# A change to a kernel

A Trainium2 kernel in raw Bass. Each change is traced through the code before it is run; then its result is given, and at the end why.

## The inputs

From the reference program:

~~~python
kernel_name = 'mk_adaln_d2_jaxref_r8_6ee58f'
~~~

The reference program's inputs, by name, type and shape:

~~~text
L0_attn_x_bld: float32 [32, 256, 128]
L0_attn_Wq: float32 [128, 16, 64]
L0_attn_Wkv_down: float32 [128, 32]
L0_attn_Wk_up: float32 [32, 16, 64]
L0_attn_Wv_up: float32 [32, 16, 64]
L0_attn_Wout: float32 [16, 64, 128]
L0_ffn_sg_w: float32 [256, 128]
L0_ffn_su_w: float32 [256, 128]
L0_ffn_sd_w: float32 [128, 256]
L0_ffn_router_w: float32 [8, 128]
L0_ffn_routing_bias: float32 [8]
L0_ffn_wg: float32 [8, 256, 128]
L0_ffn_wu: float32 [8, 256, 128]
L0_ffn_wd: float32 [8, 128, 256]
L0_c: float32 [32, 128]
L0_wmod: float32 [128, 768]
L1_attn_W_z: float32 [128, 128]
L1_attn_W_params: float32 [96, 128]
L1_attn_conv_w: float32 [128, 1, 4]
L1_attn_W_dt: float32 [128, 64]
L1_attn_b_dt: float32 [128]
L1_attn_A_log: float32 [128, 16]
L1_attn_D: float32 [128]
L1_attn_W_out: float32 [128, 128]
L1_ffn_W_r: float32 [128, 128]
L1_ffn_W_k: float32 [128, 128]
L1_ffn_W_v: float32 [128, 128]
L1_ffn_mu_r: float32 [128]
L1_ffn_mu_k: float32 [128]
L1_c: float32 [32, 128]
L1_wmod: float32 [128, 768]
~~~

## The kernel

This version passes the check below. Parts that the changes do not touch are left out, as marked.

~~~python
from contextlib import ExitStack
import concourse.bass as bass
from concourse import mybir
P = 128
SEQ = 256
# ... lines 6 to 12 stand in the diff
PAIRS = HEADS // 2
GROUPS = HEADS // 4
NEXP = 8
NALL = NEXP + 1
NST = 16
RDT = 64
TAPS = 4
# ... lines 20 to 26 left out
AX = mybir.AxisListType.X
ds = bass.ds
SH_A, SC_A, GA, SH_B, SC_B, GB = range(6)
class Shared:
    pass
def constants(nc, ctx, S):
    def sb(name, shape, dt=F32):
        return ctx.enter_context(nc.sbuf_tensor(name, shape, dt))
    S.mod = [sb("mod0", [P, 6, NSEQ + PAD]), sb("mod1", [P, 6, NSEQ + PAD])]
    S.meanw = sb("meanw", [P, P])
    S.center = sb("center", [P, P])
    S.ident = sb("ident", [P, P])
    S.identb = sb("identb", [P, P], BF16)
    S.eps = sb("eps", [P, 1])
    S.spare = sb("spare", [P, 8])
def constants_and_modulation(nc, w, S, loads):
    with ExitStack() as loc:
        def lsb(name, shape, dt=F32):
            return loc.enter_context(nc.sbuf_tensor(name, shape, dt))
# ... lines 46 to 51 left out
        sem = lambda n: loc.enter_context(nc.semaphore(n))
        loaded, silu_done, mod_done, filled, gate_step = map(
            sem, ["loaded", "silu_done", "mod_done", "filled", "gate_step"])
        S.spent_from = loaded.num
        with nc.Block() as block:
            @block.sync
            def _(sp):
                for l in range(2):
                    sp.dma_start(cT[l][:], w[f"c{l}"]).then_inc(loaded, 16)
                    sp.dma_start(wmod[l][:], w[f"wmod{l}"]).then_inc(loaded, 16)
                for sem_loaded, dst, src in loads:
                    sp.dma_start(dst, src).then_inc(sem_loaded, 16)
            @block.scalar
            def _(act):
                act.wait_ge(loaded, 64)
                for l in range(2):
                    nc.scalar.activation(sc[l][:], cT[l][:], ACT.Silu).then_inc(silu_done, 1)
# ... lines 69 to 77 left out
            def _(pool):
# ... lines 79 to 85 left out
                nc.gpsimd.affine_select(out=S.ident[:], in_=S.ident[:], compare_op=ALU.not_equal, fill=1.0,
                                        base=0, pattern=[[-1, P]], channel_multiplier=1).then_inc(filled, 1)
# ... lines 88 to 115 left out
    sb = lambda name, shape: ctx.enter_context(nc.sbuf_tensor(name, shape, F32))
    S.wq = sb("wq", [HD, HEADS, P])
    S.wku = sb("wku", [HD, HEADS, LD])
    S.wvu = sb("wvu", [HD, HEADS, LD])
    S.wo = sb("wo", [HD, HEADS, P])
    S.wlat = sb("wlat", [P, 3, LD])
    return ([(S.wq[:], w["wqT"]), (S.wku[:], w["wkuT"]), (S.wvu[:], w["wvuT"]), (S.wo[:], w["wo"])]
            + [(S.wlat[:, r, :], w["wlat"]) for r in range(3)])
def attention(nc, w, S):
    with ExitStack() as ctx:
        def sb(name, shape, dt=F32):
            return ctx.enter_context(nc.sbuf_tensor(name, shape, dt))
# ... lines 128 to 136 left out
        lnv = sb("lnv", [P, SEQ])
        rstd = sb("rstd", [P, SEQ])
        H = sb("H", [P, 2, SEQ])
# ... lines 140 to 152 left out
        psQ, psC, psM, psY = pb("psQ", 1), pb("psC", 1), pb("psM", 1), pb("psY", 1)
        with ExitStack() as pre:
            sem = lambda n: pre.enter_context(nc.semaphore(n))
# ... lines 156 to 204 left out
        S.spent = range(S.spent_from, nm_out.num + 1)
# ... lines 206 to 208 left out
        mod = S.mod[0]
        with nc.Block() as block:
# ... lines 211 to 217 left out
                def var(n):
                    pe.wait_ge(sq_done, n + 1)
                    nc.tensor.matmul(psM[:, 0:SEQ], S.meanw[:], sq[:], start=True, stop=True).then_inc(var_done, 1)
# ... lines 221 to 383 left out
                def square(n):
                    act.wait_ge(xc_done, n + 1)
                    nc.scalar.activation(sq[:], xc[:], ACT.Square).then_inc(sq_done, 1)
                def inv_std(n):
                    act.wait_ge(var_done, n + 1)
                    nc.scalar.activation(lnv[:], psM[:, 0:SEQ], ACT.Ln, bias=S.eps[:, 0:1]).then_inc(lnv_done, 1)
                    act.wait_ge(lnv_done, n + 1)
                    nc.scalar.activation(rstd[:], lnv[:], ACT.Exp, scale=-0.5).then_inc(rstd_done, 1)
# ... lines 392 to 454 left out
            def _(pool):
                def causal(n, p):
                    pool.wait_ge(exp_done, n * PAIRS + (p + 1 + EXP0))
                    near = prob[:, p % 4, :].rearrange("p (b k q) -> p b k q", b=3, k=2)[:, 0:3:2, :, :]
                    nc.gpsimd.affine_select(out=near, in_=near, compare_op=ALU.is_ge, fill=zero, base=0,
                                            pattern=[[0, 2], [0, 2], [1, P]], channel_multiplier=-1
# ... lines 461 to 466 left out
            def _(dve):
# ... lines 468 to 471 left out
                def normalize(n, par):
# ... lines 473 to 477 left out
                def latent_lo(n, par):
                    dve.wait_ge(lat_hi, n + 1)
                    rows = slice(LD, 2 * LD)
# ... lines 481 to 507 left out
                def residual(n):
                    dve.wait_ge(y_done, n + 1)
                    x = S.X[:, ds(n * SEQ, SEQ)]
                    nc.vector.scalar_tensor_tensor(x, psY[:, 0:SEQ], mod[:, GA, ds(n, 1)], x, ALU.mult, ALU.add
                                                   ).then_inc(x_done, 1)
# ... lines 513 to 532 left out
                def step(n, par, left=2):
# ... lines 534 to 562 left out
MT = 512
NT = TOK // MT
SPT = MT // SEQ
UNITS = 2 * NALL
LEAD = 4
SUB = MT // P
def moe_weights(nc, ctx, w, S):
    sb = lambda name, shape: ctx.enter_context(nc.sbuf_tensor(name, shape, F32))
    S.raw = [sb(n, [P, NALL, 2, P]) for n in ("rawG", "rawU")]
    S.WD = sb("WD", [P, NALL, 2, P])
    S.router = sb("router", [P, NEXP])
    S.rbias = sb("rbias", [P, SUB, NEXP])
# ... lines 575 to 580 left out
CAP = TOK + MT
BLOCKS = 2 * TOK // MT + NEXP
EMPTY = NEXP * CAP
ALLROWS = EMPTY + NEXP * MT
WORK = BLOCKS
SLOT, WEIGHT = P, P + 1
ROWW = P + 2
# ... lines 588 to 590 left out
def moe(nc, w, S):
    rows_in = nc.dram_tensor("rows_in", [ALLROWS, ROWW], F32, kind="Internal").ap()
    rows_out = nc.dram_tensor("rows_out", [OUTROWS, P], F32, kind="Internal").ap()
    with ExitStack() as ctx:
        def sb(name, shape, dt=F32):
            return ctx.enter_context(nc.sbuf_tensor(name, shape, dt))
        raw = S.raw + [S.WD]
        I32 = mybir.dt.int32
        W = sb("W_m", [P, NALL, 3, 2, 2, P], F32R)
        base = sb("base_m", [P, NEXP])
        ends = sb("ends_m", [P, NEXP], I32)
        block_e = sb("block_e", [P, WORK + 4], I32)
        block_r = sb("block_r", [P, WORK + 4], I32)
        with ExitStack() as plan:
            plan_sb = lambda name, shape, dt=F32: plan.enter_context(nc.sbuf_tensor(name, shape, dt))
            T = Shared()
            T.upto = plan_sb("upto", [P, NEXP, NEXP])
            T.limit = plan_sb("limit", [P, NEXP, NT])
            T.jj = plan_sb("jj", [P, WORK + 4])
# ... lines 610 to 624 stand in the diff
        def pb(name, n):
            return ctx.enter_context(nc.psum_tensor(name, [P, n, 512], F32))
        bias = S.rbias
        tri = sb("tri", [P, NEXP, NEXP])
        before = sb("before", [P, P], BF16)
# ... lines 630 to 648 stand in the diff
        pr = sb("pr", [P, SUB, NEXP])
        beats = sb("beats", [P, SUB, NEXP, NEXP])
        ties = sb("ties", [P, SUB, NEXP, NEXP])
        rank = sb("rank", [P, SUB, NEXP])
        mask = sb("mask_m", [P, 2, SUB, NEXP], BF16)
        away = sb("away", [P, 2, SUB, NEXP])
# ... lines 655 to 662 left out
        psX, psM, psT = pb("psX_m", 1), pb("psM_m", 1), pb("psT_m", 2)
        psG, psU, psY = pb("psG_m", 1), pb("psU_m", 1), pb("psY_d", 1)
        psR = pb("psR_m", 1)
        with ExitStack() as pre:
            sem = lambda n: pre.enter_context(nc.semaphore(n))
            high_w, filled = map(sem, ["m_high", "m_filled"])
# ... lines 669 to 675 stand in the diff
                    nc.gpsimd.memset(tri[:], 1.0)
                    nc.gpsimd.memset(T.upto[:], 1.0)
                    nc.gpsimd.memset(before[:], 1.0)
                    nc.gpsimd.memset(every[:], 1.0)
                    for e in range(NEXP):
                        nc.gpsimd.memset(T.off[:, e:e + 1], float(e * CAP))
                    nc.gpsimd.tensor_copy(look[:, 0:P], S.ident[:]).then_inc(filled, 1)
                    pool.wait_ge(filled, 1)
                    nc.gpsimd.tensor_copy(slots[:], number[:])
                    nc.gpsimd.tensor_copy(T.jj[:], T.jint[:])
                    nc.gpsimd.tensor_copy(T.limit[:], T.limint[:])
                    nc.gpsimd.affine_select(out=tri[:], in_=tri[:], compare_op=ALU.is_ge, fill=0.0, base=-1,
                                            pattern=[[1, NEXP], [-1, NEXP]], channel_multiplier=0)
                    nc.gpsimd.affine_select(out=T.upto[:], in_=T.upto[:], compare_op=ALU.is_ge, fill=0.0, base=0,
                                            pattern=[[1, NEXP], [-1, NEXP]], channel_multiplier=0)
                    nc.gpsimd.affine_select(out=before[:], in_=before[:], compare_op=ALU.is_ge, fill=0.0, base=-1,
                                            pattern=[[1, P]], channel_multiplier=-1).then_inc(filled, 1)
                    pool.wait_ge(filled, 2)
                    pool.wait_ge(S.loaded_moe, S.count_moe)
                    nc.gpsimd.tensor_copy(base[:], T.off[:])
                    nc.gpsimd.tensor_copy(look[:, P:], S.router[:])
                @block.scalar
# ... lines 698 to 722 stand in the diff
            @block.tensor
            def _(pe):
                def centered(t, first=False):
                    if not first:
                        pe.wait_ge(xn_done, t)
                    nc.tensor.matmul(psX[:, 0, :], S.center[:], S.X[:, ds(t * MT, MT)], start=True, stop=True
                                     ).then_inc(xc_done, 1)
                def var(t):
                    pe.wait_ge(sq_done, t + 1)
                    nc.tensor.matmul(psM[:, 0, :], S.meanw[:], sq[:], start=True, stop=True).then_inc(var_done, 1)
                def token_rows(t, par, first=False):
                    pe.wait_ge(h_done, t + 1)
# ... lines 735 to 741 left out
                    last.then_inc(tok_done, 1)
                def counts(t, par):
                    pe.wait_ge(route, t * ROUTE + ROUTE)
                    pe.wait_ge(place, t * PLACE + PLACE0)
# ... lines 746 to 756 left out
                def up(t, par, h, first=False):
                    if h == 0:
                        pe.wait_ge(lo_done, t + 1)
                    if not first:
                        pe.wait_ge(t_done, t * 2 + h)
# ... lines 762 to 767 left out
                def down(t, par, first=False):
                    if not first:
                        pe.wait_ge(x_done, t)
                    for h in range(2):
                        pe.wait_ge(tl_done, t * 2 + h + 1)
                        wh, wl = W[:, NEXP, 2, 0, h, :], W[:, NEXP, 2, 1, h, :]
                        nc.tensor.matmul(psY[:, 0, :], wl, th[:, par, h, :], start=(h == 0), stop=False)
# ... lines 775 to 802 stand in the diff
                    act.wait_ge(xc_done, t + 1)
# ... lines 804 to 812 stand in the diff
                        act.wait_ge(sent[at_t], sends * 16 * 2 * SUB)
                    for k in range(2):
                        nc.scalar.copy(HT[:, at_t, k, :, 0:P].rearrange("p (b c) x -> p b c x", b=2),
                                       halves(psT[:, :, 0:2 * (P + NEXP)])[:, :, :, 0:P])
                    nc.scalar.copy(HT[:, at_t, :, :, SLOT], slots[:, ds(t * SUB, SUB), :].rearrange("p s k -> p k s")
                                   ).then_inc(ht_done, 1)
                def exp_logits(t):
                    act.wait_ge(lg_done, t + 1)
                    nc.scalar.activation(elg[:], lg[:], ACT.Exp, scale=-1.0).then_inc(pr_done, 1)
                def high_part(t, par):
                    act.wait_ge(h_done, t + 1)
# ... lines 824 to 872 stand in the diff
                    for s in range(SUB):
                        for k in range(2):
                            nc.gpsimd.indirect_dma_start(
                                rows_in[:, :], bass.IndirectOffsetOnAxis(ap=idx[:, t % 4, k, s:s + 1], axis=0),
                                HT[:, t % 4, k, s, :], None).then_inc(sent[t % 4], 16)
                for i in range(4):
# ... lines 879 to 906 stand in the diff
                    for s in range(SPT):
                        x = S.X[:, ds((t * SPT + s) * SEQ, SEQ)]
                        last = nc.vector.scalar_tensor_tensor(x, psY[:, 0, s * SEQ:(s + 1) * SEQ],
                                                              mod[:, GB, ds(t * SPT + s, 1)], x, ALU.mult, ALU.add)
                    last.then_inc(x_done, 1)
                def add_bias(t, first=False):
# ... lines 913 to 915 left out
                    nc.vector.tensor_tensor(lg[:].rearrange("p (b c) e -> p b c e", b=2),
                                            halves(psT[:, :, 0:2 * (P + NEXP)])[:, :, :, P:],
                                            bias[:].rearrange("p (b c) e -> p b c e", b=2), ALU.add).then_inc(lg_done, 1)
                def choose(t, par):
# ... lines 920 to 922 left out
                    nc.vector.tensor_scalar(elg[:], elg[:], 1.0, None, ALU.add).then_inc(route, 1)
# ... lines 924 to 932 left out
                    nc.vector.tensor_tensor(beats[:], beats[:], ties[:], ALU.add).then_inc(route, 1)
                    dve.wait_ge(route, t * ROUTE + 5)
                    nc.vector.tensor_reduce(rank[:], beats[:], AX, ALU.add).then_inc(route, 1)
# ... lines 936 to 946 left out
                def rows(t, par, at_t):
                    dve.wait_ge(count_done, t + 1)
                    dve.wait_ge(place, t * PLACE + PLACE0)
                    nc.vector.tensor_tensor(at[:], psR[:, 0, 0:SUB * NEXP].rearrange("p (s e) -> p s e", s=SUB),
                                            base[:].unsqueeze(1).broadcast_to(shape4), ALU.add).then_inc(place, 1)
                    dve.wait_ge(place, t * PLACE + PLACE0 + 1)
                    nc.vector.tensor_tensor(base[:], base[:], psR[:, 0, SUB * NEXP:(SUB + 1) * NEXP], ALU.add
                                            ).then_inc(place, 1)
                    nc.vector.tensor_tensor(low[:], at[:], away[:, par, :, :], ALU.add)
                    nc.vector.tensor_tensor(high[:], at[:], away[:, par, :, :], ALU.subtract).then_inc(place, 1)
                    dve.wait_ge(place, t * PLACE + PLACE0 + 3)
                    nc.vector.tensor_reduce(dest[:, 0, :], low[:], AX, ALU.min)
                    nc.vector.tensor_reduce(dest[:, 1, :], high[:], AX, ALU.max).then_inc(place, 1)
                    dve.wait_ge(place, t * PLACE + PLACE0 + 4)
                    dve.wait_ge(ht_done, t + 1)
                    nc.vector.tensor_copy(idx[:, at_t, :, :], dest[:]).then_inc(place, 1)
                    for k in range(2):
                        last = nc.vector.tensor_tensor(hit[:, k, :, :], at[:],
                                                       dest[:, k, :].unsqueeze(2).broadcast_to(shape4), ALU.is_equal)
                    last.then_inc(place, 1)
                    dve.wait_ge(place, t * PLACE + PLACE0 + 6)
                    nc.vector.tensor_tensor(hit[:], hit[:], wt[:, par, :, :].unsqueeze(1).broadcast_to([P, 2, SUB, NEXP]),
                                            ALU.mult).then_inc(place, 1)
# ... lines 970 to 1063 stand in the diff
            return ctx.enter_context(nc.sbuf_tensor(name, shape, dt))
        def pb(name, n):
            return ctx.enter_context(nc.psum_tensor(name, [P, n, 512], F32))
        wgu = sb("wgu", [P, 2, 2, 2, 2, P], F32R)
        wdn = sb("wdn", [P, 2, 2, 2, P], F32R)
        rows = sb("rows_b", [P, 4, SUB, ROWW])
        slot = sb("slot_b", [P, 4, SUB], mybir.dt.int32)
# ... lines 1071 to 1073 left out
        sg = sb("sg_b", [P, 2, MT])
        tt = sb("tt_b", [P, 2, MT])
        th = sb("th_b", [P, 2, 2, MT], F32R)
        tl = sb("tl_b", [P, 2, 2, MT], F32R)
        yc = sb("yc_b", [P, MT])
        yr = sb("yr_b", [P, 2, SUB, P])
        psI, psG, psU, psY, psO = pb("psI", 1), pb("psG", 2), pb("psU", 2), pb("psY_m", 1), pb("psO", 1)
        names = ["in_done", "hi_done", "lo_done", "gu_done", "silu_done", "t_done", "th_done", "tl_done",
                 "down_done", "yc_done", "out_done", "yr_done", "wgu_done", "wdn_done", "slot_done"]
        (in_done, hi_done, lo_done, gu_done, silu_done, t_done, th_done, tl_done,
         down_done, yc_done, out_done, yr_done, wgu_done, wdn_done, slot_done) = [
             ctx.enter_context(nc.semaphore("e_" + n)) for n in names]
        got = [ctx.enter_context(nc.semaphore(f"e_got{i}")) for i in range(4)]
        put = [ctx.enter_context(nc.semaphore(f"e_put{i}")) for i in range(2)]
# ... lines 1088 to 1092 left out
        with nc.Block() as block:
# ... lines 1094 to 1120 left out
            def _(pe):
# ... lines 1122 to 1128 left out
                def up(b, u, h, first=False):
# ... lines 1130 to 1140 left out
                def down(b, u):
# ... lines 1142 to 1223 left out
                def gate_up(b, h, first=False):
                    dve.wait_ge(silu_done, b * 2 + h + 1)
                    if not first:
                        dve.wait_ge(tl_done, b * 2 + h - 1)
                    nc.vector.tensor_tensor(tt[:, h, :], sg[:, h, :], psU[:, h, :], ALU.mult).then_inc(t_done, 1)
                def product_low(b, u, h):
                    dve.wait_ge(th_done, b * 2 + h + 1)
                    nc.vector.tensor_tensor(tl[:, u % 2, h, :], tt[:, h, :], th[:, u % 2, h, :], ALU.subtract
                                            ).then_inc(tl_done, 1)
# ... lines 1233 to 1270 left out
        def sb(name, shape, dt=F32):
            return ctx.enter_context(nc.sbuf_tensor(name, shape, dt))
# ... lines 1273 to 1275 left out
        sum_done, x_done = [ctx.enter_context(nc.semaphore("c_" + n)) for n in ("sum_done", "x_done")]
        took = [ctx.enter_context(nc.semaphore(f"c_took{i}")) for i in range(DEEP)]
        mod = S.mod[0]
        with nc.Block() as block:
            @block.sync
            def _(sp):
                for t in range(NT):
                    if t >= DEEP:
                        sp.wait_ge(sum_done, t - DEEP + 1)
                    sp.dma_start(routed[:, t % DEEP, :, :, :], rows_out[2 * t * MT:2 * (t + 1) * MT, :].rearrange(
                        "(s p k) c -> p s k c", p=P, k=2)).then_inc(took[t % DEEP], 16)
# ... lines 1287 to 1314 left out
    sb = lambda name, shape: ctx.enter_context(nc.sbuf_tensor(name, shape, F32))
    S.wz = sb("wz", [P, P])
    S.wdd = sb("wdd", [P, P])
    S.wc = sb("wc", [P, 8, NST])
    S.wdt = sb("wdt", [P, P])
    S.wout = sb("wout_s", [P, P])
    S.conv = sb("conv", [P, TAPS])
    S.bdt = sb("bdt", [P, 1])
    S.dskip = sb("dskip", [P, 1])
    S.alog = sb("alog", [P, NST])
# ... lines 1325 to 1330 left out
        def sb(name, shape, dt=F32):
            return ctx.enter_context(nc.sbuf_tensor(name, shape, dt))
# ... lines 1333 to 1344 left out
        xn = sb("xn_s", [P, MT])
        sq = sb("sq_s", [P, MT])
        lnv = sb("lnv_s", [P, MT])
        rstd = sb("rstd_s", [P, MT])
        H = sb("H_s", [P, SPT, TAPS - 1 + SEQ])
# ... lines 1350 to 1354 left out
        part = sb("part_s", [P, SPT * ROW])
# ... lines 1356 to 1374 left out
        psX, psM, psC, psY, psD = pb("psX_s", 1), pb("psM_s", 1), pb("psC_s", 2), pb("psY_s", 2), pb("psD_s", 2)
# ... lines 1376 to 1411 left out
                def _(act):
                    act.wait_ge(S.loaded_mamba, S.count_mamba)
                    nc.scalar.activation(ea[:], alog[:], ACT.Exp).then_inc(expd, 1)
# ... lines 1415 to 1417 left out
                    def after(ins):
                        n[0] += 1
                        ins.then_inc(vstep, 1)
                        dve.wait_ge(vstep, n[0])
# ... lines 1422 to 1447 left out
                def _(pe):
                    pe.wait_ge(vstep, 5)
                    nc.tensor.transpose(psM[0:4 * NST, 0, 0:P], cs4[:].rearrange("p r n -> p (r n)"), S.ident[:])
                    nc.tensor.matmul(psX[:, 0, 0:NST], onesq[:], is_small[:], start=True, stop=True).then_inc(made, 1)
# ... lines 1452 to 1464 left out
        mod = S.mod[1]
# ... lines 1466 to 1470 left out
                def centered(t, first=False):
                    if not first:
                        pe.wait_ge(sz_done, t)
                    nc.tensor.matmul(psX[:, 0, :], S.center[:], S.X[:, ds(t * MT, MT)],
                                     start=True, stop=True).then_inc(xc_done, 1)
                def var(t, first=False):
                    pe.wait_ge(sq_done, t + 1)
                    if not first:
                        pe.wait_ge(gd_done, t - 1)
                    nc.tensor.matmul(psM[:, 0, :], S.meanw[:], sq[:], start=True, stop=True).then_inc(var_done, 1)
# ... lines 1481 to 1552 left out
                def square(t):
                    act.wait_ge(xc_done, t + 1)
                    nc.scalar.activation(sq[:], psX[:, 0, :], ACT.Square).then_inc(sq_done, 1)
                def inv_std(t):
                    act.wait_ge(var_done, t + 1)
                    nc.scalar.activation(lnv[:], psM[:, 0, :], ACT.Ln, bias=S.eps[:, 0:1]).then_inc(lnv_done, 1)
                    act.wait_ge(lnv_done, t + 1)
                    nc.scalar.activation(rstd[:], lnv[:], ACT.Exp, scale=-0.5).then_inc(rstd_done, 1)
# ... lines 1561 to 1703 left out
                def normalize(t):
                    dve.wait_ge(rstd_done, t + 1)
                    nc.vector.tensor_tensor(xn[:], psX[:, 0, :], rstd[:], ALU.mult).then_inc(xn_done, 1)
# ... lines 1707 to 1797 left out
    sb = lambda name, shape: ctx.enter_context(nc.sbuf_tensor(name, shape, F32))
    S.wr, S.wk, S.wv = sb("wr_r", [P, P]), sb("wk_r", [P, P]), sb("wv_r", [P, P])
    S.mu = sb("mu", [P, 2])
# ... lines 1801 to 1804 left out
        def sb(name, shape, dt=F32):
            return ctx.enter_context(nc.sbuf_tensor(name, shape, dt))
# ... lines 1807 to 1812 left out
        lnv = sb("lnv_r", [P, MT])
        rstd = sb("rstd_r", [P, MT])
        xn = sb("xn_r", [P, MT])
        H = sb("H_r", [P, SPT, 1 + SEQ])
# ... lines 1817 to 1826 left out
        psX, psM, psR, psK, psV = pb("psX_r", 2), pb("psM_r", 1), pb("psR_r", 2), pb("psK_r", 1), pb("psV_r", 1)
        with nc.Block() as block:
            @block.vector
            def _(dve):
                nc.vector.memset(H[:, :, 0:1], 0.0)
                nc.vector.memset(one[:], 1.0)
                dve.wait_ge(S.loaded_rwkv, S.count_rwkv)
                nc.vector.tensor_scalar(nmu[:], mu[:], -1.0, 1.0, ALU.mult, ALU.add)
# ... lines 1835 to 1841 left out
        mod = S.mod[1]
        with nc.Block() as block:
            @block.sync
            def _(sp):
                with nc.sync.Fori(0, NT) as n:
                    sp.wait_ge(x_done, n + 1)
                    sp.dma_start(S.out[:, ds(n * MT, MT)], S.X[:, ds(n * MT, MT)]).then_inc(stored, 16)
                sp.wait_ge(stored, 16 * NT)
            @block.tensor
            def _(pe):
                def centered(t, par):
                    pe.wait_ge(xn_done, t - 1 + XN0)
                    nc.tensor.matmul(psX[:, par, :], S.center[:], S.X[:, ds(t * MT, MT)],
                                     start=True, stop=True).then_inc(xc_done, 1)
                def var(t):
                    pe.wait_ge(sq_done, t + 1)
                    pe.wait_ge(lnv_done, t + LV0)
                    nc.tensor.matmul(psM[:, 0, :], S.meanw[:], sq[:], start=True, stop=True).then_inc(var_done, 1)
# ... lines 1860 to 1883 left out
                def square(t, par):
                    act.wait_ge(xc_done, t + 1)
                    nc.scalar.activation(sq[:], psX[:, par, :], ACT.Square).then_inc(sq_done, 1)
# ... lines 1887 to 1889 left out
                def inv_std(t):
                    act.wait_ge(lnv_done, t + 1 + LV0)
                    nc.scalar.activation(rstd[:], lnv[:], ACT.Exp, scale=-0.5).then_inc(rstd_done, 1)
# ... lines 1893 to 1950 left out
                def normalize(t, par):
                    dve.wait_ge(rstd_done, t + 1)
                    nc.vector.tensor_tensor(xn[:], psX[:, par, :], rstd[:], ALU.mult).then_inc(xn_done, 1)
# ... lines 1954 to 2001 left out
    S = Shared()
    S.out = out
    sem = lambda name: ctx.enter_context(nc.semaphore(name))
    with ExitStack() as ctx:
        S.X = ctx.enter_context(nc.sbuf_tensor("X", [P, TOK + PAD * SEQ], F32))
        S.loaded_x = [sem("loaded_x0"), sem("loaded_x1")]
        S.loaded_att, S.loaded_moe, S.loaded_mamba, S.loaded_rwkv = map(
            sem, ["loaded_att", "loaded_moe", "loaded_mamba", "loaded_rwkv"])
        moe_loads, mamba_loads, rwkv_loads = (moe_weights(nc, ctx, w, S), mamba_weights(nc, ctx, w, S),
                                              rwkv_weights(nc, ctx, w, S))
        S.count_moe, S.count_mamba, S.count_rwkv = (16 * len(moe_loads), 16 * len(mamba_loads),
                                                    16 * len(rwkv_loads))
# ... lines 2014 to 2033 left out
    down = lambda a: np.ascontiguousarray(np.moveaxis(np.swapaxes(a, -1, -2).reshape(a.shape[:-2] + (2, P, P)), -2, 0))
# ... lines 2035 to 2065 left out
~~~

## The check

Each version is built for the chip and then run in the instruction-level simulator with its race detector on. The run must end, and the outputs must be finite and agree with the reference within bounds. A version can fail by a data race, a semaphore race, a deadlock, NaN or inf, wrong values, a read of memory that it has not written, or a refusal by the build. The simulator fills memory that was never written with NaN and refuses most reads of bytes that still belong to an earlier tile.

## Change 1, to the kernel above

~~~diff
--- before.py
+++ after.py
@@ -6,7 +6,7 @@
 NSEQ = 32
 TOK = NSEQ * SEQ
 FIRST = 4 * SEQ
-PAD = 8
+PAD = 6
 HEADS = 16
 LD = 32
 HD = 64
@@ -610,15 +610,21 @@
             T.jint = plan_sb("jint", [P, WORK + 4], I32)
             T.limint = plan_sb("limint", [P, NEXP, NT], I32)
             T.off = plan_sb("off_m", [P, NEXP])
-            T.zeros = plan_sb("zeros_b", [P, SUB, P])
-            T.tails = plan_sb("tails", [P, 2 * NEXP, SUB, 2])
+            T.tails = plan_sb("tails", [P, NEXP, SUB, ROWW])
+            T.ends_e = plan_sb("ends_e", [P, NEXP, SUB, 2])
+            T.cnt = plan_sb("cnt_b", [P, NEXP])
+            T.more = plan_sb("more", [P, NEXP, NT])
+            T.nb = plan_sb("nb", [P, NEXP])
+            T.cum3 = plan_sb("cum3", [P, NEXP, NEXP])
+            T.cum = plan_sb("cum", [P, NEXP])
+            T.past = plan_sb("past", [P, WORK + 4, NEXP])
+            T.ej, T.skip, T.rj, T.part = [plan_sb(n, [P, WORK + 4]) for n in ("ej", "skip_b", "rj", "part_b")]
             T.spill = plan_sb("spill", [P, 2 * NEXP, SUB], I32)
             T.cleared = plan.enter_context(nc.semaphore("b_cleared"))
-            dispatch(nc, w, S, rows_in, raw, W, base, T)
-            plan_blocks(nc, S, rows_in, base, ends, block_e, block_r, T)
+            dispatch(nc, w, S, rows_in, raw, W, base, ends, block_e, block_r, T)
         expert_blocks(nc, S, rows_in, rows_out, W, block_e, block_r)
     combine(nc, S, rows_out)
-def dispatch(nc, w, S, rows_in, raw, W, base, T):
+def dispatch(nc, w, S, rows_in, raw, W, base, ends, block_e, block_r, T):
     with ExitStack() as ctx:
         def sb(name, shape, dt=F32):
             return ctx.enter_context(nc.sbuf_tensor(name, shape, dt))
@@ -630,19 +636,17 @@
         every = sb("every", [P, P], BF16)
         look = sb("look", [P, P + NEXP])
         sq = sb("sq_m", [P, MT])
-        lnv = sb("lnv_m", [P, MT])
         rstd = sb("rstd_m", [P, MT])
-        xn = sb("xn_m", [P, MT])
         H = sb("H_m", [P, 2, MT])
         Hh = sb("Hh_m", [P, 2, MT], F32R)
         Hl = sb("Hl_m", [P, 2, MT], F32R)
-        sg = sb("sg_m", [P, 2, MT])
-        tt = sb("tt_m", [P, 2, MT])
+        sg = sb("sg_m", [P, MT])
+        tt = sb("tt_m", [P, MT])
         th = sb("th_m", [P, 2, 2, MT], F32R)
         tl = sb("tl_m", [P, 2, 2, MT], F32R)
         HT = sb("HT_m", [P, 4, 2, SUB, ROWW])
-        number = sb("number", [P, (NT + 4) * SUB, 2], mybir.dt.int32)
-        slots = sb("slots", [P, (NT + 4) * SUB, 2])
+        number = sb("number", [P, NT * SUB, 2], mybir.dt.int32)
+        slots = sb("slots", [P, NT * SUB, 2])
         idx = sb("idx_m", [P, 4, 2, SUB], mybir.dt.int32)
         lg = sb("lg", [P, SUB, NEXP])
         elg = sb("elg", [P, SUB, NEXP])
@@ -669,7 +673,8 @@
             with nc.Block() as block:
                 @block.gpsimd
                 def _(pool):
-                    nc.gpsimd.iota(number[:], pattern=[[2 * P, (NT + 4) * SUB], [1, 2]], base=0, channel_multiplier=2)
+                    nc.gpsimd.sem_clear(S.spent)
+                    nc.gpsimd.iota(number[:], pattern=[[2 * P, NT * SUB], [1, 2]], base=0, channel_multiplier=2)
                     nc.gpsimd.iota(T.spill[:], pattern=[[MT, 2 * NEXP], [P, SUB]], base=DUMP, channel_multiplier=1)
                     nc.gpsimd.iota(T.jint[:], pattern=[[1, WORK + 4]], base=0, channel_multiplier=0)
                     nc.gpsimd.iota(T.limint[:], pattern=[[0, NEXP], [MT, NT]], base=0, channel_multiplier=0)
@@ -698,25 +703,32 @@
                 def _(act):
                     act.wait_ge(S.loaded_moe, S.count_moe)
                     for i, t in enumerate(raw):
-                        nc.scalar.copy(W[:, :, i, 0, :, :], t[:]).then_inc(high_w, 1)
+                        nc.scalar.copy(W[:, NEXP, i, 0, :, :], t[:, NEXP, :, :]).then_inc(high_w, 1)
                 @block.vector
                 def _(dve):
                     for i, t in enumerate(raw):
                         dve.wait_ge(high_w, i + 1)
-                        nc.vector.tensor_tensor(W[:, :, i, 1, :, :], t[:], W[:, :, i, 0, :, :], ALU.subtract)
+                        nc.vector.tensor_tensor(W[:, NEXP, i, 1, :, :], t[:, NEXP, :, :], W[:, NEXP, i, 0, :, :],
+                                                ALU.subtract)
         names = ["xc_done", "sq_done", "var_done", "lnv_done", "rstd_done", "xn_done", "h_done", "hi_done", "lo_done",
                  "tok_done", "lg_done", "ht_done", "pr_done", "route", "count_done", "place", "gu_done", "silu_done",
-                 "t_done", "th_done", "tl_done", "down_done", "x_done", "tails_done"]
+                 "t_done", "th_done", "tl_done", "down_done", "x_done", "tails_done", "wh_done", "step", "ends_done"]
         (xc_done, sq_done, var_done, lnv_done, rstd_done, xn_done, h_done, hi_done, lo_done,
          tok_done, lg_done, ht_done, pr_done, route, count_done, place, gu_done, silu_done,
-         t_done, th_done, tl_done, down_done, x_done, tails_done) = [
+         t_done, th_done, tl_done, down_done, x_done, tails_done, wh_done, step, ends_done) = [
              ctx.enter_context(nc.semaphore("m_" + n)) for n in names]
         sent = [ctx.enter_context(nc.semaphore(f"m_sent{i}")) for i in range(4)]
         ROUTE, PLACE, PLACE0 = 11, 9, 1
         mod = S.mod[0]
         shape4 = [P, SUB, NEXP]
         big4 = [P, SUB, NEXP, NEXP]
-        FIRST_H, FIRST_T, FIRST_X = 3, 3, 4
+        LAST = NT - 4
+        def there(t):
+            return not isinstance(t, int) or t < NT
+        def tail(engine, queue, e):
+            end = engine.value_load(ends[0:1, e:e + 1], min_val=e * CAP, max_val=e * CAP + TOK)
+            queue.dma_start(rows_in[ds(end, MT), :].rearrange("(s p) c -> p s c", p=P), T.tails[:, e, :, :]
+                            ).then_inc(T.cleared, 16)
         def halves(t):
             return t.rearrange("p b (c x) -> p b c x", c=2)
         with nc.Block() as block:
@@ -775,28 +787,40 @@
                         nc.tensor.matmul(psY[:, 0, :], wh, th[:, par, h, :], start=False, stop=False)
                         last = nc.tensor.matmul(psY[:, 0, :], wh, tl[:, par, h, :], start=False, stop=(h == 1))
                     last.then_inc(down_done, 1)
-                for t in range(3):
-                    centered(t, first=(t == 0))
-                    var(t)
-                    if t < 2:
-                        token_rows(t, t, first=(t == 0))
-                        for h in range(2):
-                            up(t, t, h, first=(t == 0 and h == 0))
-                    if t == 1:
-                        down(0, 0, first=True)
+                centered(0, first=True)
+                var(0)
+                centered(1)
+                token_rows(0, 0, first=True)
+                var(1)
+                centered(2)
+                token_rows(1, 1)
+                var(2)
+                counts(0, 0)
+                up(0, 0, 0, first=True)
+                up(0, 0, 1)
+                up(1, 1, 0)
+                down(0, 0, first=True)
+                up(1, 1, 1)
                 centered(3)
                 var(3)
-                counts(0, 0)
-                with nc.tensor.Fori(0, NT // 2) as j:
-                    for par in range(2):
-                        n = j * 2 + par
+                def turn(n, par):
+                    if there(n + 2):
+                        token_rows(n + 2, par)
                         up(n + 2, par, 0)
+                    if there(n + 1):
                         down(n + 1, 1 - par)
-                        token_rows(n + 2, par)
+                    if there(n + 2):
                         up(n + 2, par, 1)
+                    if there(n + 1):
+                        counts(n + 1, 1 - par)
+                    if there(n + 4):
                         centered(n + 4)
                         var(n + 4)
-                        counts(n + 1, 1 - par)
+                with nc.tensor.Fori(0, LAST // 2) as j:
+                    for par in range(2):
+                        turn(j * 2 + par, par)
+                for n in range(LAST, NT):
+                    turn(n, n % 2)
             @block.scalar
             def _(act):
                 def square(t):
@@ -804,9 +828,9 @@
                     nc.scalar.activation(sq[:], psX[:, 0, :], ACT.Square).then_inc(sq_done, 1)
                 def inv_std(t):
                     act.wait_ge(var_done, t + 1)
-                    nc.scalar.activation(lnv[:], psM[:, 0, :], ACT.Ln, bias=S.eps[:, 0:1]).then_inc(lnv_done, 1)
+                    nc.scalar.activation(rstd[:], psM[:, 0, :], ACT.Ln, bias=S.eps[:, 0:1]).then_inc(lnv_done, 1)
                     act.wait_ge(lnv_done, t + 1)
-                    nc.scalar.activation(rstd[:], lnv[:], ACT.Exp, scale=-0.5).then_inc(rstd_done, 1)
+                    nc.scalar.activation(rstd[:], rstd[:], ACT.Exp, scale=-0.5).then_inc(rstd_done, 1)
                 def row_copy(t, at_t, sends):
                     act.wait_ge(tok_done, t + 1)
                     if sends is not None:
@@ -824,49 +848,74 @@
                     nc.scalar.copy(Hh[:, par, :], H[:, par, :]).then_inc(hi_done, 1)
                 def silu(t, h):
                     act.wait_ge(gu_done, t * 2 + h + 1)
-                    nc.scalar.activation(sg[:, h, :], psG[:, 0, :], ACT.Silu).then_inc(silu_done, 1)
+                    nc.scalar.activation(sg[:], psG[:, 0, :], ACT.Silu).then_inc(silu_done, 1)
                 def product_high(t, par, h):
                     act.wait_ge(t_done, t * 2 + h + 1)
-                    nc.scalar.copy(th[:, par, h, :], tt[:, h, :]).then_inc(th_done, 1)
-                def shared_half(t, par):
+                    nc.scalar.copy(th[:, par, h, :], tt[:]).then_inc(th_done, 1)
+                def shared_half(t, par, between):
                     for h in range(2):
                         silu(t, h)
+                        if h == 1 and between:
+                            high_part(t + 1, 1 - par)
                         product_high(t, par, h)
                 nc.scalar.preload_act_table_set("natural_log_exp_and_others")
-                for t in range(3):
-                    square(t)
-                    inv_std(t)
-                    high_part(t, t % 2)
-                    if t < 2:
-                        row_copy(t, t, None)
-                        exp_logits(t)
-                        shared_half(t, t)
+                square(0)
+                inv_std(0)
+                square(1)
+                high_part(0, 0)
+                row_copy(0, 0, None)
+                inv_std(1)
+                exp_logits(0)
+                square(2)
+                high_part(1, 1)
+                row_copy(1, 1, None)
+                inv_std(2)
+                exp_logits(1)
+                shared_half(0, 0, False)
+                shared_half(1, 1, True)
+                nc.scalar.preload_act_table_set("natural_log_exp_and_others")
                 square(3)
                 inv_std(3)
-                def turn(t, u, sends):
-                    shared_half(t, u % 2)
-                    high_part(t + 1, (u + 1) % 2)
-                    square(t + 2)
-                    row_copy(t, u, sends)
-                    inv_std(t + 2)
-                    exp_logits(t)
+                def turn(n, u, sends):
+                    if there(n + 2):
+                        row_copy(n + 2, (u + 2) % 4, sends)
+                        shared_half(n + 2, u % 2, there(n + 3))
+                        nc.scalar.preload_act_table_set("natural_log_exp_and_others")
+                    if there(n + 4):
+                        square(n + 4)
+                        inv_std(n + 4)
+                    if there(n + 2):
+                        exp_logits(n + 2)
                 for u in range(4):
-                    turn(u + 2, (u + 2) % 4, 1 if u >= 2 else None)
-                with nc.scalar.Fori(1, NT // 4) as j:
+                    turn(u, u, 1 if u >= 2 else None)
+                with nc.scalar.Fori(1, LAST // 4) as j:
                     for u in range(4):
-                        turn(j * 4 + u + 2, (u + 2) % 4, j + (u + 2) // 4)
+                        turn(j * 4 + u, u, j + (u + 2) // 4)
+                for u in range(4):
+                    turn(LAST + u, u, LAST // 4 + (u + 2) // 4)
+                for i, t in enumerate(raw):
+                    nc.scalar.copy(W[:, 0:NEXP, i, 0, :, :], t[:, 0:NEXP, :, :]).then_inc(wh_done, 1)
+                act.wait_ge(ends_done, 1)
+                for e in range(1, NEXP, 2):
+                    tail(nc.scalar, act, e)
             @block.sync
             def _(sp):
                 sp.wait_ge(tails_done, 1)
                 for n in range(NEXP):
                     here = rows_in[EMPTY + n * MT:EMPTY + (n + 1) * MT, :].rearrange("(s p) c -> p s c", p=P)
-                    sp.dma_start(here[:, :, 0:P], T.zeros[:]).then_inc(T.cleared, 16)
-                    sp.dma_start(here[:, :, P:], T.tails[:, NEXP + n, :, :]).then_inc(T.cleared, 16)
+                    sp.dma_start(here[:, :, 0:P], T.tails[:, n, :, 0:P]).then_inc(T.cleared, 16)
+                    sp.dma_start(here[:, :, P:], T.ends_e[:, n, :, :]).then_inc(T.cleared, 16)
+                sp.wait_ge(ends_done, 1)
+                for e in range(0, NEXP, 2):
+                    tail(nc.sync, sp, e)
+                sp.wait_ge(T.cleared, 16 * 3 * NEXP)
             @block.gpsimd
             def _(pool):
-                nc.gpsimd.memset(T.zeros[:], 0.0)
-                nc.gpsimd.memset(T.tails[:, :, :, 1], 0.0)
-                nc.gpsimd.tensor_copy(T.tails[:, :, :, 0], T.spill[:]).then_inc(tails_done, 1)
+                nc.gpsimd.memset(T.tails[:, :, :, 0:SLOT], 0.0)
+                nc.gpsimd.memset(T.tails[:, :, :, WEIGHT], 0.0)
+                nc.gpsimd.memset(T.ends_e[:, :, :, 1], 0.0)
+                nc.gpsimd.tensor_copy(T.ends_e[:, :, :, 0], T.spill[:, NEXP:, :])
+                nc.gpsimd.tensor_copy(T.tails[:, :, :, SLOT], T.spill[:, 0:NEXP, :]).then_inc(tails_done, 1)
                 for t in range(NT):
                     pool.wait_ge(ht_done, t + 1)
                     pool.wait_ge(place, t * PLACE + PLACE0 + PLACE)
@@ -879,28 +928,29 @@
                     pool.wait_ge(sent[i], 16 * 2 * SUB * NT // 4)
             @block.vector
             def _(dve):
-                def normalize(t, par, first=False, early=False):
+                def normalize(t, par, early=False):
                     dve.wait_ge(rstd_done, t + 1)
-                    if not first:
-                        dve.wait_ge(h_done, t)
-                    nc.vector.tensor_tensor(xn[:], psX[:, 0, :], rstd[:], ALU.mult).then_inc(xn_done, 1)
+                    if not early:
+                        dve.wait_ge(tok_done, t - 1)
+                    h = H[:, par, :]
+                    nc.vector.tensor_tensor(h, psX[:, 0, :], rstd[:], ALU.mult).then_inc(xn_done, 1)
                     dve.wait_ge(xn_done, t + 1)
-                    if not first and not early:
-                        dve.wait_ge(tok_done, t - 1)
                     for s in range(SPT):
-                        cols = slice(s * SEQ, (s + 1) * SEQ)
-                        last = nc.vector.tensor_scalar(H[:, par, cols], xn[:, cols], mod[:, SC_B, ds(t * SPT + s, 1)],
+                        cols = h[:, s * SEQ:(s + 1) * SEQ]
+                        last = nc.vector.tensor_scalar(cols, cols, mod[:, SC_B, ds(t * SPT + s, 1)],
                                                        mod[:, SH_B, ds(t * SPT + s, 1)], ALU.mult, ALU.add)
                     last.then_inc(h_done, 1)
                 def low_part(t, par):
                     dve.wait_ge(hi_done, t + 1)
                     nc.vector.tensor_tensor(Hl[:, par, :], H[:, par, :], Hh[:, par, :], ALU.subtract).then_inc(lo_done, 1)
-                def gate_up(t, h):
+                def gate_up(t, h, first=False):
                     dve.wait_ge(silu_done, t * 2 + h + 1)
-                    nc.vector.tensor_tensor(tt[:, h, :], sg[:, h, :], psU[:, 0, :], ALU.mult).then_inc(t_done, 1)
+                    if not first:
+                        dve.wait_ge(tl_done, t * 2 + h)
+                    nc.vector.tensor_tensor(tt[:], sg[:], psU[:, 0, :], ALU.mult).then_inc(t_done, 1)
                 def product_low(t, par, h):
                     dve.wait_ge(th_done, t * 2 + h + 1)
-                    nc.vector.tensor_tensor(tl[:, par, h, :], tt[:, h, :], th[:, par, h, :], ALU.subtract
+                    nc.vector.tensor_tensor(tl[:, par, h, :], tt[:], th[:, par, h, :], ALU.subtract
                                             ).then_inc(tl_done, 1)
                 def residual(t):
                     dve.wait_ge(down_done, t + 1)
@@ -970,94 +1020,80 @@
                     dve.wait_ge(place, t * PLACE + PLACE0 + 7)
                     nc.vector.tensor_reduce(HT[:, at_t, :, :, WEIGHT], hit[:], AX, ALU.add).then_inc(place, 2)
                 nc.vector.memset(S.spare[:, 0:1], 0.0).then_inc(place, PLACE0)
-                for t in range(3):
-                    normalize(t, t % 2, first=(t == 0), early=(t < 2))
-                    low_part(t, t % 2)
-                    if t < 2:
-                        add_bias(t, first=(t == 0))
-                        if t == 0:
-                            choose(0, 0)
-                        for h in range(2):
-                            gate_up(t, h)
-                            product_low(t, t, h)
+                normalize(0, 0, early=True)
+                low_part(0, 0)
+                add_bias(0, first=True)
+                normalize(1, 1, early=True)
+                choose(0, 0)
+                low_part(1, 1)
+                add_bias(1)
+                gate_up(0, 0, first=True)
+                product_low(0, 0, 0)
+                gate_up(0, 1)
+                product_low(0, 0, 1)
+                normalize(2, 0)
+                gate_up(1, 0)
+                product_low(1, 1, 0)
                 residual(0)
-                with nc.vector.Fori(0, NT // 4) as j:
+                gate_up(1, 1)
+                low_part(2, 0)
+                product_low(1, 1, 1)
+                def turn(n, u):
+                    par = u % 2
+                    rows(n, par, u)
+                    if there(n + 1):
+                        choose(n + 1, 1 - par)
+                    if there(n + 2):
+                        gate_up(n + 2, 0)
+                    if there(n + 1):
+                        residual(n + 1)
+                    if there(n + 2):
+                        product_low(n + 2, par, 0)
+                    if there(n + 3):
+                        normalize(n + 3, 1 - par)
+                    if there(n + 2):
+                        gate_up(n + 2, 1)
+                    if there(n + 3):
+                        low_part(n + 3, 1 - par)
+                    if there(n + 2):
+                        product_low(n + 2, par, 1)
+                        add_bias(n + 2)
+                with nc.vector.Fori(0, LAST // 4) as j:
                     for u in range(4):
-                        n, par = j * 4 + u, u % 2
-                        rows(n, par, u)
-                        gate_up(n + 2, 0)
-                        product_low(n + 2, par, 0)
-                        residual(n + 1)
-                        gate_up(n + 2, 1)
-                        normalize(n + 3, 1 - par)
-                        choose(n + 1, 1 - par)
-                        product_low(n + 2, par, 1)
-                        low_part(n + 3, 1 - par)
-                        add_bias(n + 2)
-def plan_blocks(nc, S, rows_in, base, ends, block_e, block_r, T):
-    with ExitStack() as ctx:
-        def sb(name, shape, dt=F32):
-            return ctx.enter_context(nc.sbuf_tensor(name, shape, dt))
-        sem = lambda n: ctx.enter_context(nc.semaphore(n))
-        step, ends_done = map(sem, ["b_step", "b_ends"])
-        cnt = sb("cnt_b", [P, NEXP])
-        more = sb("more", [P, NEXP, NT])
-        nb = sb("nb", [P, NEXP])
-        cum3 = sb("cum3", [P, NEXP, NEXP])
-        cum = sb("cum", [P, NEXP])
-        COUNT = WORK + 4
-        past = sb("past", [P, COUNT, NEXP])
-        gone = sb("gone", [P, COUNT, NEXP])
-        ej = sb("ej", [P, COUNT])
-        skip = sb("skip_b", [P, COUNT])
-        rj = sb("rj", [P, COUNT])
-        part = sb("part_b", [P, COUNT])
-        with nc.Block() as block:
-            @block.gpsimd
-            def _(pool):
-                nc.gpsimd.sem_clear(S.spent)
-            @block.vector
-            def _(dve):
-                n = [0]
+                        turn(j * 4 + u, u)
+                for u in range(4):
+                    turn(LAST + u, u)
+                done = [0]
                 def after(ins):
-                    n[0] += 1
+                    done[0] += 1
                     ins.then_inc(step, 1)
-                    dve.wait_ge(step, n[0])
+                    dve.wait_ge(step, done[0])
+                dve.wait_ge(place, NT * PLACE + PLACE0)
                 nc.vector.tensor_copy(ends[:], base[:]).then_inc(ends_done, 1)
-                after(nc.vector.tensor_tensor(cnt[:], base[:], T.off[:], ALU.subtract))
-                after(nc.vector.tensor_tensor(more[:], cnt[:].unsqueeze(2).broadcast_to([P, NEXP, NT]), T.limit[:], ALU.is_gt))
-                after(nc.vector.tensor_reduce(nb[:], more[:], AX, ALU.add))
-                after(nc.vector.tensor_tensor(cum3[:], T.upto[:], nb[:].unsqueeze(1).broadcast_to([P, NEXP, NEXP]), ALU.mult))
-                after(nc.vector.tensor_reduce(cum[:], cum3[:], AX, ALU.add))
-                wide = [P, COUNT, NEXP]
-                after(nc.vector.tensor_tensor(past[:], cum[:].unsqueeze(1).broadcast_to(wide),
+                after(nc.vector.tensor_tensor(T.cnt[:], base[:], T.off[:], ALU.subtract))
+                after(nc.vector.tensor_tensor(T.more[:], T.cnt[:].unsqueeze(2).broadcast_to([P, NEXP, NT]), T.limit[:],
+                                              ALU.is_gt))
+                after(nc.vector.tensor_reduce(T.nb[:], T.more[:], AX, ALU.add))
+                after(nc.vector.tensor_tensor(T.cum3[:], T.upto[:], T.nb[:].unsqueeze(1).broadcast_to([P, NEXP, NEXP]),
+                                              ALU.mult))
+                after(nc.vector.tensor_reduce(T.cum[:], T.cum3[:], AX, ALU.add))
+                wide = [P, WORK + 4, NEXP]
+                after(nc.vector.tensor_tensor(T.past[:], T.cum[:].unsqueeze(1).broadcast_to(wide),
                                               T.jj[:].unsqueeze(2).broadcast_to(wide), ALU.is_le))
-                nc.vector.tensor_tensor(gone[:], past[:], nb[:].unsqueeze(1).broadcast_to(wide), ALU.mult)
-                after(nc.vector.tensor_reduce(ej[:], past[:], AX, ALU.add))
-                after(nc.vector.tensor_reduce(skip[:], gone[:], AX, ALU.add))
-                after(nc.vector.tensor_tensor(part[:], T.jj[:], skip[:], ALU.subtract))
-                after(nc.vector.tensor_scalar(part[:], part[:], float(MT), None, ALU.mult))
-                after(nc.vector.scalar_tensor_tensor(rj[:], ej[:], float(CAP), part[:], ALU.mult, ALU.add))
-                after(nc.vector.tensor_scalar(rj[:], rj[:], float(ALLROWS - MT), None, ALU.min))
-                after(nc.vector.tensor_scalar(ej[:], ej[:], float(NEXP - 1), None, ALU.min))
-                nc.vector.tensor_copy(block_e[:], ej[:])
-                nc.vector.tensor_copy(block_r[:], rj[:])
-            def tail(engine, queue, e):
-                end = engine.value_load(ends[0:1, e:e + 1], min_val=e * CAP, max_val=e * CAP + TOK)
-                here = rows_in[ds(end, MT), :].rearrange("(s p) c -> p s c", p=P)
-                queue.dma_start(here[:, :, 0:P], T.zeros[:]).then_inc(T.cleared, 16)
-                queue.dma_start(here[:, :, P:], T.tails[:, e, :, :]).then_inc(T.cleared, 16)
-            @block.sync
-            def _(sp):
-                sp.wait_ge(ends_done, 1)
-                for e in range(0, NEXP, 2):
-                    tail(nc.sync, sp, e)
-                sp.wait_ge(T.cleared, 16 * 4 * NEXP)
-            @block.scalar
-            def _(act):
-                act.wait_ge(ends_done, 1)
-                for e in range(1, NEXP, 2):
-                    tail(nc.scalar, act, e)
+                after(nc.vector.tensor_reduce(T.ej[:], T.past[:], AX, ALU.add))
+                after(nc.vector.tensor_tensor(T.past[:], T.past[:], T.nb[:].unsqueeze(1).broadcast_to(wide), ALU.mult))
+                after(nc.vector.tensor_reduce(T.skip[:], T.past[:], AX, ALU.add))
+                after(nc.vector.tensor_tensor(T.part[:], T.jj[:], T.skip[:], ALU.subtract))
+                after(nc.vector.tensor_scalar(T.part[:], T.part[:], float(MT), None, ALU.mult))
+                after(nc.vector.scalar_tensor_tensor(T.rj[:], T.ej[:], float(CAP), T.part[:], ALU.mult, ALU.add))
+                after(nc.vector.tensor_scalar(T.rj[:], T.rj[:], float(ALLROWS - MT), None, ALU.min))
+                after(nc.vector.tensor_scalar(T.ej[:], T.ej[:], float(NEXP - 1), None, ALU.min))
+                nc.vector.tensor_copy(block_e[:], T.ej[:])
+                nc.vector.tensor_copy(block_r[:], T.rj[:])
+                for i, t in enumerate(raw):
+                    dve.wait_ge(wh_done, i + 1)
+                    nc.vector.tensor_tensor(W[:, 0:NEXP, i, 1, :, :], t[:, 0:NEXP, :, :], W[:, 0:NEXP, i, 0, :, :],
+                                            ALU.subtract)
 def expert_blocks(nc, S, rows_in, rows_out, W, block_e, block_r):
     with ExitStack() as ctx:
         def sb(name, shape, dt=F32):
~~~

### Trace

1. Hunks in diff order.
 - `PAD` 8→6 shrinks `S.X` and `S.mod`.
 - Plan tensors: `T.zeros` goes, `T.tails` becomes [P,8,4,130], and `T.ends_e`, `T.cnt` through `T.part` are added. `plan_blocks` is folded into `dispatch`.
 - `lnv`, `xn` go; `sg`, `tt` lose a half; `number`, `slots` shrink to NT*SUB.
 - `sem_clear(S.spent)` moves to the pre block.
 - The pre block splits only shared expert weights; `wh_done`, `step`, `ends_done` are added.
 - PE, Act and DVE get new prologues, `turn` and a peeled end guarded by `there`.
 - Sync and Act issue the tails inside the main block; the block plan runs at the end of DVE.

2. Space. Bytes per partition at `dispatch`:
 - X (8192+1536)*4 = 38912; moe weights 27808; mamba 2648; rwkv 1544; constants 3652 with mod at 1824.
 - W, base, ends and blocks 55712.
 - T: upto, limit, jj, jint, limint, off 1664; tails 16640; the rest 3488; sum 21792.
 - dispatch, printed names: 1312 + 4096 + 12288 + 4096 + 16384 + 16640 + 1024 + 512 + 2048 + 512 = 58912.

 The printed sum is 210980 against about 212992 (the Trainium skill's SBUF page gives 224 − 16 KiB as usable). Lines 655 to 662 hide `at`, `low`, `high`, `dest`, `hit`, `wt`, about 928 by their use, giving 211908. Roughly 1 KiB is left; hidden names could eat it, so this stays an open but smaller risk.

3. Padding. In dispatch the highest index is now `centered(n + 4)` with n ≤ 11, so tile 15; no pad is read. `slots[:, ds(t*SUB, SUB), :]` ends at 64 = NT*SUB. Lookahead of the other layers lies in lines left out.

4. Prologue, does anything cycle?
 - PE: c0, v0, c1 (xn 1), tok0 (h 1), v1, c2 (xn 2), tok1, v2, counts(0), up00, up01, up10, down0, up11, c3, v3.
 - Act: square(1) needs c1, which needs normalize(0). inv_std(1) needs v1, which follows tok0 and needs square(1), already done. square(2) needs c2, which needs normalize(1), which needs inv_std(1).
 - DVE: add_bias(0) needs tok0, normalize(1) next, choose(0) needs exp_logits(0), low_part(1) needs high_part(1).
 - counts(0) waits route 11 and place 1, met by choose(0) and the `S.spare` memset, both before gate_up(0,0).
 - shared_half(1) runs silu(1,1), then high_part(2), which needs normalize(2); DVE issued that before gate_up(1,0). residual(0) needs down0, whose tl values 1 and 2 are already posted, and up11 follows down0.

 No cycle on printed waits.

5. Turn 0 and a middle turn. PE token_rows(2), up(2,0), down(1) with tl 3 and 4 and x_done 1, up(2,1), counts(1) with place 10, c4. DVE rows(0) posts 1+1+1+1+1+1+1+2 = 9, so place is 10. choose(1) has pr_done 2. normalize(3) precedes gate_up(2,1), while Act places high_part(3) after silu(2,1); each needs only earlier work. Turn n repeats this with every count shifted.

6. Last turns. n=13: token_rows(15), up(15), down(14), counts(14); Act exp_logits(15). n=14: choose(15), residual(15), down(15), counts(15). n=15: only rows(15). high_part(15) comes from shared_half(14) because `there(15)` holds; shared_half(15) has no successor. Place ends at 16*9+1 = 145, the value DVE waits for.

7. Single `sg` and `tt`: may they be overwritten early? silu(t,1) waits gu_done, and `pe.wait_ge(t_done, t * 2 + h)` puts up(t,1) behind gate_up(t,0), the reader of sg. tt is guarded by `dve.wait_ge(tl_done, t * 2 + h)`, and product_low itself waits th_done, so both readers are finished.

8. In-place H and rstd. normalize(t) waits tok_done t−1, so token_rows(t−2) has finished; high_part(t−2) is covered by low_part(t−2), earlier on DVE. Ln(t) into rstd follows square(t), which follows centered(t), which waits xn_done t, the last read of rstd. Exp waits lnv_done.

9. Hh, Hl, th. high_part(t) now sits after silu(t−1,1), whose gu_done follows all up(t−2) matmuls; the TensorE page says matmuls complete in program order. Hl follows through hi_done. product_high(t) waits t_done, and residual(t−2), which waits down(t−2), precedes gate_up(t,0) on DVE.

10. HT reuse. Turn n writes slot (n+2)%4; the first reuse is t=4 with sends 1. In the loop t//4 = j+(u+2)//4, and t=14, 15 use 3. Counts match 128 increments per use.

11. DRAM tails beside scatters. Tail DMAs no longer sit behind the pool's `sent` waits. Do they touch the same rows? Scatter rows for e lie below `ends[e]`, tails cover end to end+512, and CAP = TOK+MT keeps them inside e. Disjoint. `T.cleared` gets 16+8 DMAs, 24*16 = `16 * 3 * NEXP`.

12. T.tails on Act. Sync waits tails_done; Act's `tail(nc.scalar, act, e)` waits only ends_done. Who orders the pool's write of T.tails? The pool issues its scatters after that copy in its FIFO, and Act has waited `sent` three times. The GPSIMD page warns that a core may start the next instruction while others still write, so this chain is order of issue plus thousands of later pool actions, not a direct wait. It is the weakest edge; a strict detector could report it.

13. Planning chain and W. Each `after` waits its own step; `T.past` is reduced into ej before the in-place multiply, and skip follows it. `block_e` and `block_r` read ej and rj after completed steps. W for routed experts is copied on Act, then subtracted after wh_done i+1; both precede the block's end. Shapes [P,8,2,128] agree.

14. `sem_clear`. It covers numbers of semaphores whose users were the constants and the attention stage. Moved earlier, it still follows attention's own Block. Whether allocation reuses those numbers is not printed.

15. Weighing. Schedules, counts and buffers close. Left are the roughly 1 KiB of space and the Act read of T.tails, the riskiest new access, ordered by the pool queue and `act.wait_ge(sent[at_t], sends * 16 * 2 * SUB)`. Neither is a certain fault; the forecast is a pass, with a data race as the next candidate.

Verdict before the run: it passes the check (chance of passing: 64 in 100).

### Result

The version failed with a data race.

~~~text
RaceCondition: Single-core race (core 0)
READ(tails) without proper synchronization with prior op WRITE(tails) which is Pool instruction #299, but this READ is only synchronized with Pool instructions through #298. The current op is SDMA packets on HWDGE queue of Activation (qActDynamicHW) engines 0,1,2,3,4,5,6,7,8,9,10,11,12,13,14,15 (#69 on engine 0).
Prior Instruction I-3473 :  PL Memset out=[dt.float32@tails_set:[[4160, 128], [130, 32], [1, 128]]] mode=Const constant=0 
Current Instruction I-3351 : ACT DMACopy out=[dt.float32@rows_in_set:R[Activation_tmp_3349][[130, 128], [16640, 4], [1, 130]], R64[Activation_bcreg1_lo:Activation_bcreg1_hi]] in=[dt.float32@tails_set+520:[[4160, 128], [130, 4], [1, 130]], R64[Activation_bcreg1_lo:Activation_bcreg1_hi]] queue=qActDynamicHW mode=Copy oob_is_err=True cce_op=AluOpType.bypass single_packet=False ant_dge_precooked=True  update:S[b_cleared]+=16
~~~

## Trying a fix

Step 12 found this fault. Pool #299 is `nc.gpsimd.memset(T.tails[:, :, :, 0:SLOT], 0.0)`; the Activation-queue read at `tails_set+520` is `tail(nc.scalar, act, 1)`, since 520 = SUB * ROWW. Act needs Sync's direct wait on `tails_done`; `T.ends_e` is read by Sync alone.

~~~diff
--- before.py
+++ after.py
@@ -896,4 +896,5 @@
                 for i, t in enumerate(raw):
                     nc.scalar.copy(W[:, 0:NEXP, i, 0, :, :], t[:, 0:NEXP, :, :]).then_inc(wh_done, 1)
+                act.wait_ge(tails_done, 1)
                 act.wait_ge(ends_done, 1)
                 for e in range(1, NEXP, 2):
~~~

The increment of `tails_done` sits on the last Pool write of `T.tails`, after both memsets, and the Sync reads behind the same wait raised nothing before this message. The wait adds no cycle, since the Pool needs nothing to post it, and it changes no count or space. The run had reached the tails, so what may still be hidden is later: tails beside scatters in `rows_in`, or a lookahead past `PAD = 6` in the later layers. Chance of passing: 78 in 100.

The patched version passed the check.

The passing run confirms the missing wait: the added line orders Activation's odd-expert tail reads after the Pool's last fill of `T.tails`. It cures the fault and leaves the tail DMAs in the merged Block. The fill needs no earlier wait, so the line adds no cycle and gives up no printed part of the change. No other printed place needs the same mend. The patched version was not run on a chip.

## Why change 1 failed

A read on another engine is ordered after a fill only by a wait that follows the fill's own completion. By the Trainium skill's GPSIMD page, an instruction completes when all eight cores have finished their reads and writes, so an increment on the last fill, over the same partitions, is such a signal. In the passing kernel the tails were issued in `plan_blocks`, in a separate Block after the one that filled the buffers; that boundary likely protected them.

Harm on a chip is unclear. The same page says that consecutive Pool instructions are no barrier between cores, so a scatter's completion does not prove that other cores' shares of the memset landed. Yet sixteen tiles of work lie between.

The trace in hindsight. Step 12 stood on the exact fault and even said "a strict detector could report it", but leaned on "order of issue plus thousands of later pool actions", and step 15 called the read "ordered by the pool queue" and the `sent` waits. That took a completed DMA for completion of an earlier Pool memset, although step 12 had just cited the page's warning against it.

The printed code could settle it. The fill's increment is `.then_inc(tails_done, 1)`, while the `sent` increments belong to the scatter DMAs. In the failing version the only printed wait on `tails_done` is `sp.wait_ge(tails_done, 1)`, and neither `ends_done` nor `place` depends on it in the printed lines.

"Act has waited `sent` three times" is also short: tiles 4 to 15 give twelve waits, three per slot. "Thousands of later pool actions" is far too many: the printed Pool loop issues 16·4·2 = 128 scatters, with a few dozen waits. Step 2's space risk did not come true, since the patched version passed with the same buffers.

To carry over. When reads move from a later Block into the Block that fills their buffer, check that every issuing queue waits on a signal that follows the fill's own completion, directly or through an engine that has itself waited on it. The completion of later DMAs from the filling engine did not count as that wait here.
